# A change to a kernel

A Trainium2 kernel in raw Bass. Each change is traced through the code before it is run; then its result is given, and at the end why.

## The inputs

From the reference program:

~~~python
kernel_name = 'mk_gnn_resnorm_d2_gnn_r8_73b5a0'
~~~

The reference program's inputs, by name, type and shape:

~~~text
x: float32 [12500, 128]
src: int32 [200000]
dst: int32 [200000]
L0_gnn_W_heads: float32 [8, 128, 64]
L0_gnn_a_heads: float32 [8, 128]
L0_gnn_gamma_h: float32 [8, 64]
L0_gnn_beta_h: float32 [8, 64]
L0_gnn_W_out: float32 [512, 128]
L0_gnn_a_out: float32 [256]
L0_gnn_gamma_o: float32 [128]
L0_gnn_beta_o: float32 [128]
L0_gnn_W_res: float32 [128, 128]
L0_gnn_b_res: float32 [128]
L1_gnn_Wl0: float32 [128, 128]
L1_gnn_Wr0: float32 [128, 128]
L1_gnn_b0: float32 [128]
L1_gnn_g0: float32 [128]
L1_gnn_be0: float32 [128]
L1_gnn_rm0: float32 [128]
L1_gnn_rv0: float32 [128]
L1_gnn_Wl1: float32 [128, 128]
L1_gnn_Wr1: float32 [128, 128]
L1_gnn_b1: float32 [128]
L1_gnn_g1: float32 [128]
L1_gnn_be1: float32 [128]
L1_gnn_rm1: float32 [128]
L1_gnn_rv1: float32 [128]
~~~

## The kernel

This version passes the check below. Parts that the changes do not touch are left out, as marked.

~~~python
from contextlib import ExitStack
import numpy as np
import concourse.bass as bass
from concourse import mybir
F32 = mybir.dt.float32
I32 = mybir.dt.int32
I16 = mybir.dt.int16
BF16 = mybir.dt.bfloat16
ALU = mybir.AluOpType
ACT = mybir.ActivationFunctionType
AX = mybir.AxisListType.X
ds = bass.ds
N = 12500
E = 200000
D = 128
H = 8
DH = 64
NP_ = 125
NT = N // NP_
TC = 4
CH = TC * NP_
NC = N // CH
EP = 125
ET = E // EP
TH = 8
PAIRS = TH // 2
SB = ET // (2 * TH)
NPAIR = ET // 2
WIN = 22
NS = 5
SN = N // NS
NV = NS + 1
WHOLE = NS
SW = SN + WIN
NW = N + WIN
HP = H // 2
NFC = SN // CH
# ... lines 38 to 41 left out
SLOPE = 0.2
BN_EPS = 1e-5
LN_EPS = 1e-5
DEN_EPS = 1e-10
TINY = 1.2e-38
BIG = 1e30
class Links:
    def __init__(self, eng, sem, base=0):
        self.eng, self.sem, self.base, self.k = eng, sem, base, 0
    def __call__(self, ins):
        self.k += 1
        ins.then_inc(self.sem, 1)
        self.eng.wait_ge(self.sem, self.base + self.k)
def by_chunk(eng, *stages):
    with eng.Fori(0, NC // 2) as i:
        for stage in stages:
            for u in range(2):
                stage(i * 2, u)
    for stage in stages[:len(stages) * (NC % 2)]:
        stage(NC - 1, 0)
def gnn_kernel(nc, x, src_t, dst_t, dst, W_heads, a_heads, gamma_h, beta_h, W_out, a_out, gamma_o, beta_o,
               W_res, b_res, Wl0, Wr0, b0, g0, be0, rm0, rv0, Wl1, Wr1, b1, g1, be1, rm1, rv1, out):
    ctx = ExitStack()
    with ctx:
        def sb(name, shape, dt=F32):
            return ctx.enter_context(nc.sbuf_tensor(name, shape, dt))
        def psb(name, shape):
            return ctx.enter_context(nc.psum_tensor(name, shape, F32))
        def part(buf, p, at, *dims):
            n = int(np.prod(dims))
            names = "abc"[:len(dims)]
            v = buf[0:p, at:at + n]
            if len(dims) == 1:
                return v
            return v.rearrange(f"p ({' '.join(names)}) -> p {' '.join(names)}", **dict(zip(names, dims)))
        def sem(name):
            return ctx.enter_context(nc.semaphore(name))
        def dram(name, shape, dt=F32):
            return nc.dram_tensor(name, shape, dt).ap()
# ... lines 81 to 91 left out
        acc = sb("acc", [128, H * SW])
        den = sb("den", [3 * H, NW])
# ... lines 94 to 115 left out
        smax = sb("smax", [EP, TH, H])
# ... lines 117 to 120 left out
        ident = sb("ident", [128, 128])
# ... lines 122 to 124 left out
        zeros = sb("zeros", [128, 128])
# ... lines 126 to 151 left out
        col1 = sb("col1", [128, 2 * H])
        amax = sb("amax", [128, H])
        a8 = sb("a8", [H, 1])
        t8 = sb("t8", [H, H])
        nsc = part(acc, NP_, 0, NT, 2 * H)
# ... lines 157 to 169 left out
        NCAND = 2 * NS + NV
# ... lines 171 to 192 left out
        p_den = psc[:, 2, :]
# ... lines 194 to 196 left out
        alone = sem("alone")
# ... lines 198 to 206 left out
        mx_part = sem("mx_part")
        mx_t = sem("mx_t")
# ... lines 209 to 230 left out
        dve_w = sem("dve_w")
        dve_r = sem("dve_r")
        fl_ps = sem("fl_ps")
        fl_sb = sem("fl_sb")
        fl_out = [sem(f"fl_out{i}") for i in range(2)]
        fl_free = sem("fl_free")
        rng_done = sem("rng_done")
        def phase_sems(name, plain, primed=()):
            S = {k: sem(f"{name}_{k}") for k in tuple(plain) + tuple(primed)}
            S["primed"] = [S[k] for k in primed]
            return S
        n_x = phase_sems("n_x", ("in0", "in1", "xps", "row", "out0", "out1"), ("xsb", "mps", "msb", "stored"))
        n_bn = phase_sems("n_bn", ("in0", "in1", "bc"), ("row", "stat"))
        n_msg = phase_sems("n_msg", ("in0", "in1", "bc", "out0", "out1"), ("nrm", "mps", "row", "msb", "stored"))
        n_gn = phase_sems("n_gn", ("bc",), ("row",))
        n_den = [phase_sems(f"n_d{k}", ("cp", "dif", "ex", "parts", "rs"), ("ps", "dn", "tps", "rt")) for k in range(3)]
        n_fin = [phase_sems(f"n_f{k}", ("in0", "in1", "xps", "acp", "var", "std", "row", "own_a", "own_b", "out0", "out1"),
                            ("xsb", "mps", "msb", "stored")) for k in range(3)]
        block = ctx.enter_context(nc.Block())
        ENGINES = 5
        def phase_end(eng, k):
            eng.drain().then_inc(phase, 1)
            eng.wait_ge(phase, ENGINES * k)
        def node_ranges(eng, spec, run, after=None):
            def rounds(s0, v, lo, hi):
                longest = eng.value_load(lohi[0:1, ds(v + 2 * NS, 1)], min_val=1, max_val=N)
                with eng.Fori(0, longest, WIN) as w0:
                    run(s0, v, lo, hi, w0)
            if spec["parts"]:
                with eng.Fori(0, NS) as s:
                    lo = eng.value_load(lohi[0:1, ds(s + NS, 1)], min_val=0, max_val=SB - 1)
                    hi = eng.value_load(lohi[0:1, ds(s, 1)], min_val=1, max_val=SB)
                    rounds(s * SN, s, lo, hi)
                    if after:
                        after(s)
            else:
                rounds(0, WHOLE, 0, SB)
        def halves(eng, lo, hi, nxt, front, main):
            front(lo, 0, True)
            with eng.Fori(lo, hi) as b:
                main(b, 0, lambda: front(b, 1, False))
                eng.reg_mov(nxt, b + 1)
                eng.reg_alu(nxt, nxt, SB - 1, ALU.min)
                ahead = eng.snap(nxt, min_val=0, max_val=SB - 1)
                main(b, 1, lambda: front(ahead, 0, False))
        MAX_ROUNDS = NS * (SN // WIN + 1) + 3 * (N // WIN + 1)
        MAX_BLOCKS = (SB + 1) * MAX_ROUNDS
        MAX_HALVES = 2 * MAX_BLOCKS
        def count(eng, reg, most):
            eng.reg_add(reg, reg, 1)
            return eng.snap(reg, min_val=1, max_val=most)
        def value(eng, reg, most=MAX_HALVES):
            return eng.snap(reg, min_val=1, max_val=most)
# ... lines 284 to 287 left out
        def acc_view(spec):
            return acc8 if spec["heads"] == H else acc[:, 0:NW].rearrange("p (h n) -> p h n", h=1)
        def sums(q, h):
            return psa[:, q, 0:h * WIN]
        NCHUNK = HP * NFC
        def rows_of(table, c):
            return table[ds(c * CH, CH), :].rearrange("(t p) w -> p t w", p=NP_)
        def pool_pass(eng, spec, ni, nk):
# ... lines 296 to 310 left out
            node_ranges(eng, spec, run)
        def pool_store(eng, S, primed, src, table, width):
            def store(e, u):
                eng.wait_ge(S["row"], e + (u + 1 + primed))
                eng.dma_start(rows_of(table, e + u), src[:, u, :, 0:width]).then_inc(S[f"out{u}"], 16)
            def stored(e, u):
                eng.wait_ge(S[f"out{u}"], e * 8 + 16)
                eng.sem_inc(S["stored"], 1)
            by_chunk(eng, store, stored)
        @block.gpsimd
        def _(eng):
# ... lines 322 to 325 left out
            eng.memset(ones[:, :], 1.0).then_inc(cst, 1)
            eng.memset(zeros[:, :], 0.0).then_inc(cst, 1)
            link(eng.memset(ident[:, :], 0.0))
            link(eng.memset(sel[:, :, :], 0.0))
# ... lines 330 to 339 left out
            eng.iota(iota_w[:, :], pattern=[[1, WIN]], base=0, channel_multiplier=0,
                     allow_small_or_imprecise_dtypes=True).then_inc(cst, 1)
            eng.iota(pidx[:, 0:1], pattern=[[0, 1]], base=1, channel_multiplier=1,
                     allow_small_or_imprecise_dtypes=True).then_inc(cst, 1)
            eng.iota(pidx[:, 1:2], pattern=[[0, 1]], base=SB, channel_multiplier=-1,
                     allow_small_or_imprecise_dtypes=True).then_inc(cst, 1)
            eng.sem_inc(adx_ready, 2)
            eng.sem_inc(sums_ps, 2 * PAIRS)
# ... lines 348 to 378 left out
        def sp_pass(eng, spec, regs, bases):
            nb, ni, nf, nxt = regs
            k = spec.get("k")
            def load_idx(half, block_):
                eng.dma_start(idx[:, half * TH:half * TH + TH],
                              src_t[:, ds(block_ * (2 * TH) + half * TH, TH)]).then_inc(idx_in[half], 16)
            def run(s0, v, lo, hi, w0):
                def front(blk, half, first):
                    if not spec["weighted"]:
                        return
                    f = count(eng, nf, MAX_HALVES)
                    eng.load(bases, baser[0:1, ds(v * NPAIR + blk * (2 * PAIRS) + half * PAIRS, PAIRS)])
                    eng.wait_ge(adx_ready, f + 1 if first else f)
                    for q in range(PAIRS):
                        eng.reg_add(bases[q], bases[q], w0)
                        eng.reg_alu(bases[q], bases[q], spec["cols"], ALU.min)
                        at = eng.snap(bases[q], min_val=0, max_val=spec["cols"])
                        eng.dma_start(adw[:, half, q, 0:k], spec["window"][:, ds(at + s0, WIN), :]).then_inc(adw_in[half], 16)
                def main(blk, half, next_front):
                    if half == 0:
                        count(eng, nb, MAX_BLOCKS)
                        eng.reg_add(ni, ni, 1)
                    next_front()
                    eng.reg_mov(nxt[1], blk + 1)
                    eng.reg_alu(nxt[1], nxt[1], SB - 1, ALU.min)
                    eng.wait_ge(rows_in[half], value(eng, nb) * (16 * TH))
                    load_idx(half, eng.snap(nxt[1], min_val=0, max_val=SB - 1))
# ... lines 406 to 412 left out
            def after(s):
                for i in range(NCHUNK):
                    p, ck, u = i % HP, i // HP, i % 2
                    eng.wait_ge(fl_sb, s * NCHUNK + (i + 1 + 2))
                    eng.dma_start(y1_d[p, :, ds(s * SN + ck * CH, CH)], stg[:, u, :]).then_inc(fl_out[u], 16)
                    for k in ([i - 1] if i else []) + ([i] if i == NCHUNK - 1 else []):
                        eng.wait_ge(fl_out[k % 2], s * (16 * NCHUNK // 2) + 16 * (k // 2 + 1))
                        eng.sem_inc(fl_free, 1)
            node_ranges(eng, spec, run, after)
        def sp_node(eng, S, first, second=None):
            def load(e, u):
                eng.wait_ge(S["stored"], e + (u + 1))
                eng.dma_start(xt[:, u, :, :], rows_of(first, e + u)).then_inc(S[f"in{u}"], 16)
                if second is not None:
                    eng.dma_start(ht[:, u, :, :], rows_of(second, e + u)).then_inc(S[f"in{u}"], 16)
            by_chunk(eng, load)
        def chunk(src, at):
            return src[:, :, ds(at, CH)].rearrange("c p n -> p c n")
        @block.sync
        def _(eng):
# ... lines 433 to 438 left out
            def load(dst_, src_, **kw):
                eng.dma_start(dst_, src_, **kw).then_inc(sp_in, 16)
                n_in[0] += 1
            def store(dst_, src_):
                eng.dma_start(dst_, src_).then_inc(sp_out, 16)
                n_out[0] += 1
            def store_windows(table, k):
                for r in range(3):
                    store(table[r, 0:N, :].rearrange("(t p) c -> p t c", p=NP_), nw3[:, :, r * k:(r + 1) * k])
                    store(table[r, N:NW, :], nw3[0:WIN, 0, r * k:(r + 1) * k])
# ... lines 449 to 476 left out
            def load_chunk(e, u):
                eng.wait_ge(n_bn["stat"], e + (u + 1))
                eng.dma_start(y1[:, u, :, :], chunk(y1_d, (e + u) * CH)).then_inc(n_bn[f"in{u}"], 16)
# ... lines 480 to 482 left out
            def load_again(e, u):
                eng.wait_ge(n_msg["mps"], e + (u + 1))
                eng.dma_start(y1[:, u, :, :], chunk(y1_d, (e + u) * CH)).then_inc(n_msg[f"in{u}"], 16)
# ... lines 486 to 501 left out
            def sage_weights(Wl, Wr, vectors):
                load(w_a[:, :], Wl)
                load(w_b[:, :], Wr)
                for i, vec in enumerate(vectors):
                    load(vrow[:, i, :], vec.rearrange("(o n) -> o n", o=1).to_broadcast([128, D]))
                eng.wait_ge(sp_in, 16 * n_in[0])
# ... lines 508 to 518 left out
        LOADS_T = 16 * 13
# ... lines 520 to 523 left out
        def act_pass(eng, spec, nf, nm, nxt):
            h = spec["heads"]
            def front(blk, half, first):
                f = count(eng, nf, MAX_HALVES)
                eng.wait_ge(oht_ps, f)
                eng.activation(oht[:, :, :], p_oht[0:3 * WIN, :, 0:EP], ACT.Copy).then_inc(oht_sb, 1)
            def main(blk, half, next_front):
                m = count(eng, nm, MAX_HALVES)
                eng.wait_ge(exp_arg, m)
                eng.activation(wgt[:, half, :, 0:h], s_d[:, :, 0:h], ACT.Exp).then_inc(wgt_ready, 1)
                next_front()
            def after(s):
                for i in range(NCHUNK):
                    u = i % 2
                    eng.wait_ge(fl_ps, s * NCHUNK + (i + 1))
                    eng.wait_ge(fl_free, s * NCHUNK + (i + 1))
                    eng.activation(stg[:, u, :], psa[:, u, 0:CH], ACT.Copy).then_inc(fl_sb, 1)
            node_ranges(eng, spec, lambda s0, v, lo, hi, w0: halves(eng, lo, hi, nxt, front, main), after)
        def act_den(eng, S, h):
            def copy(e, u):
                eng.wait_ge(S["ps"], e + (u + 1))
                eng.activation(dslot[0:h, u, :], den[0:h, ds((e + u) * CH, CH)], ACT.Copy).then_inc(S["cp"], 1)
            by_chunk(eng, copy)
        def act_reciprocals(eng, S, h):
            eng.wait_ge(S["dif"], 1)
            eng.activation(rest[:, 0:NT * h], rest[:, 0:NT * h], ACT.Exp, scale=-1.0).then_inc(S["ex"], 1)
            eng.wait_ge(S["parts"], 1)
            def chunk_parts(e, u):
                eng.wait_ge(S["tps"], e + (u + 1))
                eng.activation(rslot[:, u, :, 0:3 * h], rparts[:, ds((e + u) * TC, TC), 0:3 * h],
                               ACT.Copy).then_inc(S["rs"], 1)
            def turned(e, u):
                eng.wait_ge(S["tps"], e + (u + 3))
                eng.activation(recT[0:3 * h, ds((e + u) * CH, CH)].rearrange("p (t n) -> p t n", t=TC),
                               p_turn[u][0:3 * h, 0:TC, 0:NP_], ACT.Copy).then_inc(S["rt"], 1)
            by_chunk(eng, chunk_parts, turned)
        def act_node(eng, S, affine, norm):
            def copies(e, u):
                eng.wait_ge(S["mps"], e + (u + 1))
                cols = acc[:, ds((e + u) * CH, CH)]
                if affine:
                    ins = eng.activation(aT[:, u, :], cols, ACT.Identity, bias=shf[:, 0:1], scale=scl[:, 0:1])
                else:
                    ins = eng.activation(aT[:, u, :], cols, ACT.Copy)
                ins.then_inc(S["acp"], 1)
                eng.wait_ge(S["xps"], e + (u + 1))
                eng.activation(xT[:, u, :], psc[:, u, 0:CH], ACT.Copy).then_inc(S["xsb"], 1)
            def deviation(e, u):
                eng.wait_ge(S["var"], e + (u + 1))
                eng.activation(lnr[:, u, :], lnr[:, u, :], ACT.Sqrt).then_inc(S["std"], 1)
            by_chunk(eng, copies, *([deviation] if norm else []))
        def act_sqrt(eng, ap, k):
            eng.wait_ge(sqrt_arg, k)
            eng.activation(ap, ap, ACT.Sqrt).then_inc(sqrt_done, 1)
        @block.scalar
        def _(eng):
# ... lines 580 to 583 left out
            eng.activation(identb[:, :], ident[:, :], ACT.Copy)
            eng.activation(selb[:, :, :], sel[:, :, :], ACT.Copy)
            eng.activation(onesb[:, :], ones[0:3, 0:128], ACT.Copy)
            phase_end(eng, 1)
            S = n_x
            def copy_x(e, u):
                eng.wait_ge(S["mps"], e + (u + 1))
                eng.wait_ge(S["xps"], e + (u + 1))
                eng.activation(xT[:, u, :], psc[:, u, 0:CH], ACT.Copy).then_inc(S["xsb"], 1)
            by_chunk(eng, copy_x)
            phase_end(eng, 2)
            act_pass(eng, G0, nf, nm, nxt)
            phase_end(eng, 3)
            act_den(eng, n_den[0], H)
            act_reciprocals(eng, n_den[0], H)
            act_sqrt(eng, scl[:, :], 1)
            phase_end(eng, 4)
            S = n_msg
            def copy_rows(e, u):
                eng.wait_ge(S["mps"], e + (u + 3))
                eng.wait_ge(S["stored"], e + (u + 1))
                products = psa[0:NP_, 2 * u:2 * u + 2, 0:2 * (D + 2)].rearrange("p a (b k) -> p a b k", b=2)
                eng.activation(nsc[:, ds((e + u) * TC, TC), 0:2].rearrange("p (a b) k -> p a b k", a=2),
                               products[:, :, :, D:D + 2], ACT.Copy).then_inc(S["msb"], 1)
                eng.activation(rowb[:, u, :, 0:D + 1].rearrange("p (a b) k -> p a b k", a=2),
                               products[:, :, :, 0:D + 1], ACT.Copy).then_inc(S["row"], 1)
            by_chunk(eng, copy_rows)
            phase_end(eng, 5)
            act_pass(eng, G1, nf, nm, nxt)
            phase_end(eng, 6)
            act_den(eng, n_den[1], 1)
            act_reciprocals(eng, n_den[1], 1)
            act_sqrt(eng, scl[:, 0:1], 2)
            phase_end(eng, 7)
            act_node(eng, n_fin[0], True, True)
            phase_end(eng, 8)
            phase_end(eng, 9)
            act_den(eng, n_den[2], 1)
            act_sqrt(eng, vrow[:, 4, :], 3)
            phase_end(eng, 10)
            act_node(eng, n_fin[1], False, False)
            phase_end(eng, 11)
            phase_end(eng, 12)
            act_sqrt(eng, vrow[:, 4, :], 4)
            phase_end(eng, 13)
            act_node(eng, n_fin[2], False, True)
            phase_end(eng, 14)
        nwins = []
        def pe_pass(eng, spec, regs):
            nb, nf, nm, nk, nxt = regs
            h, k = spec["heads"], spec.get("k")
            def front(blk, half, first):
                count(eng, nf, MAX_HALVES)
                if not spec["weighted"]:
                    return
                eng.wait_ge(ohb_ready, value(eng, nf))
                for j in range(TH):
                    last = eng.transpose(p_oht[0:3 * WIN, j, 0:EP], ohb[:, half, j, :], identb[0:EP, 0:EP])
                last.then_inc(oht_ps, 1)
                if first:
                    scores(half)
            def scores(half):
                f = value(eng, nf)
                eng.wait_ge(oht_sb, f)
                count(eng, nwins[half], MAX_HALVES)
                eng.wait_ge(adw_in[half], value(eng, nwins[half]) * (16 * PAIRS))
                for j in range(TH):
                    last = eng.matmul(p_adx[0:EP, j * k:(j + 1) * k], oht[:, j, :], adw[:, half, j // 2, 0:k],
                                      start=True, stop=True)
                last.then_inc(adx_ready, 1)
# ... lines 654 to 682 left out
            def after(s):
                eng.wait_ge(rng_done, s + 1)
                for i in range(NCHUNK):
                    p, ck, u = i % HP, i // HP, i % 2
                    eng.wait_ge(fl_sb, s * NCHUNK + (i + 1))
                    for r in range(2):
                        last = eng.matmul(psa[:, u, 0:CH], wz[:, 2 * p + r, :],
                                          acc8[:, 2 * p + r, ck * CH:(ck + 1) * CH], start=(r == 0), stop=(r == 1))
                    last.then_inc(fl_ps, 1)
                eng.wait_ge(fl_sb, (s + 1) * NCHUNK + 2)
            def run(s0, v, lo, hi, w0):
                kk = count(eng, nk, MAX_HALVES)
                eng.wait_ge(sums_used, kk * PAIRS + PAIRS)
                if spec["count"]:
                    eng.matmul(p_dens[1][0:h, 0:PAIRS * WIN], zeros[:, 0:h], ones[:, 0:PAIRS * WIN],
                               start=True, stop=True)
                for q in range(PAIRS):
                    eng.matmul(sums(q, h), zeros[:, :], ones[:, 0:h * WIN], start=True, stop=True).then_inc(sums_ps, 1)
                halves(eng, lo, hi, nxt, front, main)
            node_ranges(eng, spec, run, after)
        def pe_max(eng, h, k):
            eng.wait_ge(mx_part, k)
            eng.transpose(p_den[0:h, 0:EP], col1[0:EP, 0:h], ident[0:EP, 0:EP]).then_inc(mx_t, 1)
            eng.wait_ge(mx_diag, k)
            eng.matmul(p_adx[:, 0:h], ones[0:h, 0:128], t8[0:h, 0:h], start=True, stop=True).then_inc(mx_bc, 1)
        def pe_den(eng, S, h):
            def turn(e, u):
                eng.wait_ge(S["dn"], e + (u + 1))
                eng.wait_ge(S["cp"], e + (u + 1))
                eng.sem_inc(alone, 1)
                for t in range(TC):
                    last = eng.transpose(psa[0:NP_, u, t * h:(t + 1) * h], dslot[0:h, u, t * NP_:(t + 1) * NP_],
                                         ident[0:h, 0:h])
                last.then_inc(S["ps"], 1)
            by_chunk(eng, turn)
        def pe_reciprocals(eng, S, h):
            def turn(e, u):
                eng.wait_ge(S["rt"], e + (u + 1))
                eng.wait_ge(S["rs"], e + (u + 1))
                for t in range(TC):
                    last = eng.transpose(p_turn[u][0:3 * h, t, 0:NP_], rslot[:, u, t, 0:3 * h], identb[0:NP_, 0:NP_])
                last.then_inc(S["tps"], 1)
            by_chunk(eng, turn)
            eng.wait_ge(S["rt"], NC + 2)
            eng.sem_inc(alone, 1)
        def pe_transpose(eng, S, tile, loads):
            def stage(e, u):
                eng.wait_ge(S[f"in{u}"], e * (8 * loads) + 16 * loads)
                eng.wait_ge(S["xsb"], e + (u + 1))
                for t in range(TC):
                    last = eng.transpose(psc[:, u, t * NP_:(t + 1) * NP_], tile[:, u, t, :], ident[0:NP_, 0:NP_])
                last.then_inc(S["xps"], 1)
            return stage
        def pe_node(eng, S, tile, loads, left_w, right_w, bias, split):
            def products(e, u):
                eng.wait_ge(S["msb"], e + (u + 1))
                eng.wait_ge(S["acp"], e + (u + 1))
                eng.wait_ge(S["xsb"], e + (u + 3))
                for t in range(TC):
                    o = psa[0:NP_, u, t * D:(t + 1) * D]
                    cols = slice(t * NP_, (t + 1) * NP_)
                    left_o = psa[0:NP_, 2 + u, t * D:(t + 1) * D] if split else o
                    eng.matmul(left_o, aT[:, u, cols], left_w, start=True, stop=split)
                    eng.matmul(o, xT[:, u, cols], right_w, start=split, stop=False)
                    last = eng.matmul(o, ones[0:1, 0:NP_], bias, start=False, stop=True)
                last.then_inc(S["mps"], 1)
            by_chunk(eng, pe_transpose(eng, S, tile, loads), products)
        @block.tensor
        def _(eng):
# ... lines 752 to 756 left out
            eng.wait_ge(cand_ready, 1)
            eng.transpose(p_den[0:NCAND, 0:SB], cand[:, :], ident[0:SB, 0:SB]).then_inc(cand_t, 1)
            eng.wait_ge(lh_col, 1)
            eng.matmul(p_adx[0:1, 0:NCAND], ccol[:, 0:1], ident[0:NCAND, 0:NCAND], start=True, stop=True).then_inc(lh_row, 1)
            phase_end(eng, 1)
            S = n_x
            def node_scores(e, u):
                eng.wait_ge(S["msb"], e + (u + 1))
                eng.wait_ge(S["xsb"], e + (u + 3))
                for t in range(TC):
                    last = eng.matmul(psa[0:NP_, u, t * 2 * H:(t + 1) * 2 * H], xT[:, u, t * NP_:(t + 1) * NP_],
                                      wa[:, :], start=True, stop=True)
                last.then_inc(S["mps"], 1)
            by_chunk(eng, pe_transpose(eng, S, xt, 1), node_scores)
            eng.wait_ge(S["xsb"], NC + 2)
            pe_max(eng, H, 1)
            phase_end(eng, 2)
            pe_pass(eng, G0, regs)
            phase_end(eng, 3)
            pe_max(eng, H, 2)
            pe_den(eng, n_den[0], H)
            pe_reciprocals(eng, n_den[0], H)
            def spread_chunk(banks, e, u):
                for p in range(HP):
                    last = eng.matmul(banks[:, p, 0:CH], selb[:, p, :], recT[:, ds((e + u) * CH, CH)],
                                      start=True, stop=True)
                return last
            def spread_heads(e, u):
                eng.wait_ge(n_bn["row"], e + (u + 1))
                spread_chunk((psa, psc)[u], e, u).then_inc(n_bn["bc"], 1)
# ... lines 787 to 792 left out
            S = n_msg
            def spread_again(e, u):
                eng.wait_ge(S["nrm"], e + (u + 2))
                spread_chunk(psc, e, u).then_inc(S["bc"], 1)
            def messages(e, u):
                eng.wait_ge(S["nrm"], e + (u + 3))
                eng.wait_ge(S["row"], e + (u + 1))
                for t in range(TC):
                    o = psa[0:NP_, 2 * u + t // 2, (t % 2) * (D + 2):(t % 2 + 1) * (D + 2)]
                    for p in range(HP):
                        eng.matmul(o, y1[:, u, p, t * NP_:(t + 1) * NP_], wob[:, p, :], start=(p == 0), stop=False)
                    last = eng.matmul(o, ones[0:1, 0:NP_], brow[:, :], start=False, stop=True)
                last.then_inc(S["mps"], 1)
            by_chunk(eng, spread_again, messages)
            pe_max(eng, 1, 3)
            phase_end(eng, 5)
            pe_pass(eng, G1, regs)
            phase_end(eng, 6)
            pe_max(eng, 1, 4)
            pe_den(eng, n_den[1], 1)
            pe_reciprocals(eng, n_den[1], 1)
            def spread_row(e, u):
                eng.wait_ge(n_gn["row"], e + (u + 1))
                eng.matmul(psa[:, u, 0:CH], onesb[:, :], recT[0:3, ds((e + u) * CH, CH)],
                           start=True, stop=True).then_inc(n_gn["bc"], 1)
            by_chunk(eng, spread_row)
            phase_end(eng, 7)
            pe_node(eng, n_fin[0], xt, 1, ident[:, :], w_a[:, :], bres[:, :], False)
            phase_end(eng, 8)
            pe_pass(eng, S0, regs)
# ... lines 823 to 833 left out
            def __init__(self, eng, sem_, reg):
                self.eng, self.sem, self.reg, self.k = eng, sem_, reg, 0
                self.base = eng.snap(reg, min_val=0, max_val=16 * MAX_HALVES)
            def __call__(self, ins):
                self.k += 1
                ins.then_inc(self.sem, 1)
                self.eng.wait_ge(self.sem, self.base + self.k)
            def end(self):
                self.eng.reg_add(self.reg, self.reg, self.k)
        def dve_pass(eng, spec, regs, bases):
# ... lines 844 to 846 left out
            def pairs(ap):
                return ap.rearrange("p (q i) -> p q i", i=2)
            def run(s0, v, lo, hi, w0):
                def base_at(blk, half):
                    return ds(v * NPAIR + blk * (2 * PAIRS) + half * PAIRS, PAIRS)
# ... lines 852 to 895 left out
                    def weighted_onehots(q):
                        if q == 0:
                            eng.wait_ge(wgt_ready, m)
                        two = slice(2 * q, 2 * q + 2)
                        eng.tensor_tensor(rhs[:, half, two, 0:h * WIN].rearrange("p t (h j) -> p t h j", h=h),
                                          oh[:, half, two, :].unsqueeze(2).to_broadcast([EP, 2, h, WIN]),
                                          wgt[:, half, two, 0:h].unsqueeze(3).to_broadcast([EP, 2, h, WIN]),
                                          ALU.mult).then_inc(rhs_ready, 1)
                    add_sums(1 - half, weighted_onehots)
                    set_bases(blk, half)
                def set_bases(blk, half):
                    eng.load(bases, baser[0:1, base_at(blk, half)])
                    for q in range(PAIRS):
                        eng.reg_add(bases[q], bases[q], w0)
                        eng.reg_alu(bases[q], bases[q], spec["cols"], ALU.min)
                def add_sums(half, before=None):
                    kk = count(eng, nk, MAX_HALVES)
                    link = DynLinks(eng, dve_w, nl)
# ... lines 914 to 934 left out
            def after(s):
                link = Links(eng, dve_r, s * (NCHUNK + 3))
                link(eng.tensor_scalar(s1col[:, :], s1col[:, :], float(SN), None, ALU.add))
                link(eng.memset(roff[:, :], 0.0))
                eng.sem_inc(rng_done, 1)
                for i in range(NCHUNK):
                    p, ck = i % HP, i // HP
                    eng.wait_ge(fl_ps, s * NCHUNK + (i + 1))
                    end = SW if ck == NFC - 1 else (ck + 1) * CH
                    link(eng.memset(acc8[:, 2 * p:2 * p + 2, ck * CH:end], 0.0))
                link(eng.tensor_scalar(den[0:H, ds(s * SN + SN, WIN)], ones[0:H, 0:WIN], 0.0, None, ALU.mult))
                eng.sem_inc(alone, 1)
            node_ranges(eng, spec, run, after)
        @block.vector
        def _(eng):
            regs = [eng.alloc_register(f"{n}_dve") for n in ("nb", "nf", "nm", "nk", "nxt", "nl")]
            bases = [eng.alloc_register(f"base_dve{q}") for q in range(PAIRS)]
            for r in regs:
                eng.reg_mov(r, 0)
            link = Links(eng, dve_l)
            ts, tt = eng.tensor_scalar, eng.tensor_tensor
            def dve_max(h, src, k):
                eng.tensor_reduce(col1[0:EP, 0:h], src.rearrange("p m h -> p h m"), axis=AX, op=ALU.max).then_inc(mx_part, 1)
                eng.wait_ge(mx_t, k)
                link(eng.tensor_reduce(a8[0:h, :], p_den[0:h, 0:EP], axis=AX, op=ALU.max))
                ts(t8[0:h, 0:h], ident[0:h, 0:h], a8[0:h, 0:1], None, ALU.mult).then_inc(mx_diag, 1)
                eng.wait_ge(mx_bc, k)
                link(eng.tensor_copy(amax[:, 0:h], p_adx[:, 0:h]))
            def window_rows(h):
                sc, k = nsc[:, :, h:2 * h], 2 * h + 1
                link(tt(nlr[:, :, 0:h], sc, amax[0:NP_, 0:h].unsqueeze(1).to_broadcast([NP_, NT, h]), ALU.add))
                link(eng.scalar_tensor_tensor(nwin[:, :, h:2 * h], nlr[:, :, 0:h], SLOPE, nlr[:, :, 0:h], ALU.mult, ALU.max))
                link(eng.tensor_copy(nwin[:, :, 0:h], sc))
                link(eng.tensor_copy(bnode[:, 0:NT * h].rearrange("p (t h) -> p t h", h=h), nwin[:, :, h:2 * h]))
                link(eng.memset(nwin[:, :, 2 * h:2 * h + 1], 1.0))
                rest = nwin[:, :, 0:k]
                for r in range(3):
                    link(eng.tensor_copy(nw3[:, :, r * k:(r + 1) * k], rest))
                    if r < 2:
                        link(tt(nres[:, :, 0:k], rest, nw3[:, :, r * k:(r + 1) * k], ALU.subtract))
                        rest = nres[:, :, 0:k]
                eng.sem_inc(win_ready, 1)
            def clear_sums(cols_den):
                link(eng.memset(acc[:, :], 0.0))
                if cols_den:
                    link(eng.memset(den[:, :], 0.0))
            eng.wait_ge(cst, 8)
            eng.wait_ge(sp_in, LOADS_1)
            link(eng.tensor_copy(dstf[:, :], dsti))
            link(eng.tensor_copy(pairs_f, pairs_i))
            by_pair = pairs_f.rearrange("p (q n) -> p q n", n=2 * EP)
            link(eng.tensor_reduce(gmin[:, :], by_pair, axis=AX, op=ALU.min))
            link(eng.tensor_reduce(gmax[:, :], by_pair, axis=AX, op=ALU.max))
            for v in range(NV):
                s0, s1 = (0, N) if v == WHOLE else (v * SN, (v + 1) * SN)
                link(ts(tb_b[:, v, :], gmin[:, :], float(s0), float(s1), ALU.max, ALU.min))
                link(ts(tb_r[:, v, :], tb_b[:, v, :], float(-s0), None, ALU.add))
                link(ts(tb_e[:, v, :], gmax[:, :], float(s1 - 1), None, ALU.min))
# ... lines 993 to 1006 left out
            eng.wait_ge(cand_t, 1)
            eng.tensor_reduce(ccol[:, :], p_den[0:NCAND, 0:SB], axis=AX, op=ALU.max).then_inc(lh_col, 1)
            eng.wait_ge(lh_row, 1)
            link(eng.tensor_copy(lh[:, :], p_adx[0:1, 0:NCAND]))
# ... lines 1011 to 1023 left out
            for r in range(2):
                pv = prod.rearrange("p (c j) -> p c j", c=HP)
                link(tt(pv, woa[:, :, 0:D], ao_bc[:, r, :].unsqueeze(1).to_broadcast([128, HP, D]), ALU.mult))
                link(eng.tensor_reduce(woa[:, :, D + r], pv, axis=AX, op=ALU.add))
            link(eng.memset(smax[:, :, :], -BIG))
            link(eng.memset(s1col[:, :], float(SN)))
            link(eng.memset(roff[:, :], 0.0))
            eng.wait_ge(sp_in, LOADS_T)
            link(eng.tensor_copy(basef[:, :, :].rearrange("p v q -> p (v q)"), basei))
            phase_end(eng, 1)
            S = n_x
            def score_rows(e, u):
                eng.wait_ge(S[f"in{u}"], e * 8 + 16)
                eng.tensor_copy(rowb[:, u, :, 0:D], xt[:, u, :, :])
                eng.wait_ge(S["mps"], e + (u + 3))
                sc = psa[0:NP_, u, 0:TC * 2 * H].rearrange("p (t k) -> p t k", t=TC)
                eng.tensor_copy(rowb[:, u, :, D:D + H], sc[:, :, 0:H]).then_inc(S["row"], 1)
                eng.tensor_copy(nsc[:, ds((e + u) * TC, TC), :], sc).then_inc(S["msb"], 1)
            by_chunk(eng, score_rows)
            eng.wait_ge(S["msb"], NC + 2)
            dve_max(H, nsc[:, :, 0:H], 1)
            window_rows(H)
            phase_end(eng, 2)
            clear_sums(True)
            dve_pass(eng, G0, regs, bases)
            phase_end(eng, 3)
            dve_max(H, smax[:, :, :], 2)
            def denominators(S, h):
                def keep(e, u):
                    eng.wait_ge(S["ps"], e + (u + 3))
                    ts(dnode[:, ds((e + u) * (TC * h), TC * h)], psa[0:NP_, u, 0:TC * h], 1.0, None,
                       ALU.mult).then_inc(S["dn"], 1)
                by_chunk(eng, keep)
                eng.wait_ge(S["dn"], NC + 2)
                eng.sem_inc(alone, 1)
            def reciprocals(S, h, loads):
                def by_node(buf):
                    return buf[:, 0:NT * h].rearrange("p (t h) -> p t h", h=h)
                eng.wait_ge(sp_in, loads)
                link(tt(by_node(rest), by_node(bnode), amax[0:NP_, 0:h].unsqueeze(1).to_broadcast([NP_, NT, h]),
                        ALU.subtract))
                eng.sem_inc(S["dif"], 1)
                eng.wait_ge(S["ex"], 1)
                dn = dnode[:, 0:NT * h]
                link(eng.scalar_tensor_tensor(dn, rest[:, 0:NT * h], DEN_EPS, dn, ALU.mult, ALU.add))
                link(ts(dn, dn, TINY, None, ALU.max))
                link(eng.reciprocal(dn, dn))
                left = by_node(dnode)
                for r in range(3):
                    part_r = rparts[:, :, r * h:(r + 1) * h]
                    link(eng.tensor_copy(part_r, left))
                    if r < 2:
                        link(tt(by_node(rest), left, part_r, ALU.subtract))
                        left = by_node(rest)
                eng.sem_inc(S["parts"], 1)
            denominators(n_den[0], H)
            reciprocals(n_den[0], H, LOADS_4)
            def normalise_heads(e, u):
                S = n_bn
                eng.wait_ge(S[f"in{u}"], e * 8 + 16)
                eng.wait_ge(S["bc"], e + (u + 1))
                yv = y1[:, u, :, :]
                tt(yv, yv, (psa, psc)[u][:, :, 0:CH], ALU.mult).then_inc(S["row"], 1)
                eng.wait_ge(S["row"], e + (u + 3))
                for p in range(HP):
                    last = eng.bn_stats(stats[:, p, ds(e + u, 1), :].rearrange("p o k -> p (o k)"), y1[:, u, p, :])
                last.then_inc(S["stat"], 1)
# ... lines 1091 to 1094 left out
            def inverse_sqrt(out_, var, eps, k):
                link(ts(out_, var, eps, None, ALU.add))
                eng.sem_inc(sqrt_arg, 1)
                eng.wait_ge(sqrt_done, k)
                link(eng.reciprocal(out_, out_))
            def batch_norm(n, gamma, beta, k):
                for p in range(n):
                    link(eng.bn_aggr(mv[:, p, :], stats[:, p, :, :].rearrange("p c k -> p (c k)")))
                inverse_sqrt(scl[:, 0:n], mv[:, 0:n, 1], BN_EPS, k)
                link(tt(scl[:, 0:n], scl[:, 0:n], gamma, ALU.mult))
                link(tt(shf[:, 0:n], mv[:, 0:n, 0], scl[:, 0:n], ALU.mult))
                link(tt(shf[:, 0:n], beta, shf[:, 0:n], ALU.subtract))
# ... lines 1107 to 1110 left out
            eng.wait_ge(bias_ps, 1)
            link(eng.tensor_copy(brow[:, :], p_den[0:1, 0:D + 2]))
            phase_end(eng, 4)
            S = n_msg
            def normalise_again(e, u):
                eng.wait_ge(S[f"in{u}"], e * 8 + 16)
                eng.wait_ge(S["bc"], e + (u + 1))
                yv = y1[:, u, :, :]
                tt(yv, yv, psc[:, :, 0:CH], ALU.mult).then_inc(S["nrm"], 1)
            by_chunk(eng, normalise_again)
            eng.wait_ge(S["msb"], NC + 2)
            dve_max(1, nsc[:, :, 0:1], 3)
            window_rows(1)
            phase_end(eng, 5)
            clear_sums(True)
            link(eng.memset(smax[:, :, :], -BIG))
            link(eng.memset(s1col[:, :], float(N)))
            link(eng.memset(roff[:, :], 0.0))
            dve_pass(eng, G1, regs, bases)
            phase_end(eng, 6)
            dve_max(1, smax[:, :, 0:1], 4)
            denominators(n_den[1], 1)
            reciprocals(n_den[1], 1, LOADS_7)
            def normalise(e, u):
                S = n_gn
                eng.wait_ge(S["bc"], e + (u + 1))
                cols = acc[:, ds((e + u) * CH, CH)]
                tt(cols, cols, psa[:, u, 0:CH], ALU.mult).then_inc(S["row"], 1)
                eng.wait_ge(S["row"], e + (u + 3))
                eng.bn_stats(stats[:, 0, ds(e + u, 1), :].rearrange("p o k -> p (o k)"), cols)
# ... lines 1141 to 1146 left out
            def product(bank):
                return psa[0:NP_, bank, 0:TC * D].rearrange("p (t n) -> p t n", t=TC)
            def means_and_rest(own, e, u):
                z = zt[:, u, :, :]
                own(tt(z, product(2 + u), rcnt[:, ds((e + u) * TC, TC)].unsqueeze(2).to_broadcast([NP_, TC, D]), ALU.mult))
                own(tt(z, z, product(u), ALU.add))
            def layer_norm(S, split):
                def centre(e, u):
                    own = Links(eng, S["own_a"], (e + u) * (6 if split else 4))
                    eng.wait_ge(S["mps"], e + (u + 3))
                    eng.wait_ge(S["stored"], e + (u + 1))
                    z = zt[:, u, :, :]
                    if split:
                        means_and_rest(own, e, u)
                    own(tt(z, z if split else product(u), xt[:, u, :, :], ALU.add))
                    eng.sem_inc(S["msb"], 1)
                    for t in range(TC):
                        last = eng.bn_stats(lnst[:, u, t, :], zt[:, u, t, :])
                    own(last)
                    eng.sem_inc(alone, 1)
                    for t in range(TC):
                        last = eng.bn_aggr(lnmv[:, u, t, :], lnst[:, u, t, :])
                    own(last)
                    own(ts(lnr[:, u, :], lnmv[:, u, :, 1], LN_EPS, None, ALU.add))
                    eng.sem_inc(S["var"], 1)
                def scale(e, u):
                    own = Links(eng, S["own_b"], (e + u) * 2)
                    eng.wait_ge(S["std"], e + (u + 1))
                    own(eng.reciprocal(lnr[:, u, :], lnr[:, u, :]))
                    for t in range(TC):
                        z = zt[:, u, t, :]
                        last = ts(z, z, lnmv[:, u, t, 0:1], lnr[:, u, t:t + 1], ALU.subtract, ALU.mult)
                    own(last)
                    eng.sem_inc(S["row"], 1)
                by_chunk(eng, centre, scale)
            layer_norm(n_fin[0], False)
            phase_end(eng, 8)
            clear_sums(True)
            link(eng.memset(roff[:, :], 0.0))
            dve_pass(eng, S0, regs, bases)
            phase_end(eng, 9)
            def fold(loads, k):
                eng.wait_ge(sp_in, loads)
                b_, g_, be_, rm_, rv_ = (vrow[:, i, :] for i in range(5))
                inverse_sqrt(rv_, rv_, BN_EPS, k)
                link(tt(g_, g_, rv_, ALU.mult))
                link(tt(w_a[:, :], w_a[:, :], g_, ALU.mult))
                link(tt(w_b[:, :], w_b[:, :], g_, ALU.mult))
                link(tt(b_, b_, rm_, ALU.subtract))
                link(tt(b_, b_, g_, ALU.mult))
                link(tt(brow[:, 0:D], b_[0:1, :], be_[0:1, :], ALU.add))
# ... lines 1198 to 1202 left out
            S = n_fin[1]
            def relu(e, u):
                eng.wait_ge(S["mps"], e + (u + 3))
                eng.wait_ge(S["stored"], e + (u + 1))
                own = Links(eng, S["own_a"], (e + u) * 2)
                means_and_rest(own, e, u)
                eng.sem_inc(S["msb"], 1)
                ts(zt[:, u, :, :], zt[:, u, :, :], 0.0, None, ALU.max).then_inc(S["row"], 1)
            by_chunk(eng, relu)
            phase_end(eng, 11)
            clear_sums(False)
            link(eng.memset(roff[:, :], 0.0))
            dve_pass(eng, S1, regs, bases)
            phase_end(eng, 12)
            fold(LOADS_13, 4)
            phase_end(eng, 13)
            layer_norm(n_fin[2], True)
            phase_end(eng, 14)
def kernel(x, src, dst, **weights):
    import concourse.bacc as bacc
    from concourse.bass_utils import run_bass_kernel_spmd
    def by_tile(a):
        return np.ascontiguousarray(np.asarray(a).reshape(ET, EP).T)
    w = {k.split("gnn_")[0] + k.split("gnn_")[1]: np.asarray(v) for k, v in weights.items()}
    arrays = {
        "x": np.asarray(x), "src_t": by_tile(src), "dst_t": by_tile(dst), "dst": np.asarray(dst),
        "W_heads": w["L0_W_heads"], "a_heads": w["L0_a_heads"], "gamma_h": w["L0_gamma_h"], "beta_h": w["L0_beta_h"],
        "W_out": w["L0_W_out"], "a_out": w["L0_a_out"], "gamma_o": w["L0_gamma_o"], "beta_o": w["L0_beta_o"],
        "W_res": w["L0_W_res"], "b_res": w["L0_b_res"],
    }
    for i in range(2):
        arrays[f"Wl{i}"] = w[f"L1_Wl{i}"].T
        arrays[f"Wr{i}"] = w[f"L1_Wr{i}"].T
        for k in ("b", "g", "be", "rm", "rv"):
            arrays[f"{k}{i}"] = w[f"L1_{k}{i}"]
    nc = bacc.Bacc("TRN2", target_bir_lowering=False, num_devices=1)
    feeds, args = {}, {}
    for name, a in arrays.items():
        a = np.ascontiguousarray(a)
        feeds[f"in_{name}"] = a
        args[name] = nc.dram_tensor(f"in_{name}", a.shape, mybir.dt.from_np(a.dtype), kind="ExternalInput").ap()
    args["out"] = nc.dram_tensor("out_0", (N, D), F32, kind="ExternalOutput").ap()
    gnn_kernel(nc, **args)
    return run_bass_kernel_spmd(nc, [feeds], core_ids=[0]).results[0]["out_0"]
~~~

## The check

Each version is built for the chip and then run in the instruction-level simulator with its race detector on. The run must end, and the outputs must be finite and agree with the reference within bounds. A version can fail by a data race, a semaphore race, a deadlock, NaN or inf, wrong values, a read of memory that it has not written, or a refusal by the build. The simulator fills memory that was never written with NaN and refuses most reads of bytes that still belong to an earlier tile.

## Change 1, to the kernel above

~~~diff
--- before.py
+++ after.py
@@ -20,11 +20,12 @@
 TC = 4
 CH = TC * NP_
 NC = N // CH
-EP = 125
-ET = E // EP
+EP = 128
 TH = 8
 PAIRS = TH // 2
-SB = ET // (2 * TH)
+SB = -(-E // (2 * TH * EP))
+ET = SB * 2 * TH
+NOWHERE = 2 * N
 NPAIR = ET // 2
 WIN = 22
 NS = 5
@@ -234,6 +235,7 @@
         fl_sb = sem("fl_sb")
         fl_out = [sem(f"fl_out{i}") for i in range(2)]
         fl_free = sem("fl_free")
+        den_clear = sem("den_clear")
         rng_done = sem("rng_done")
         def phase_sems(name, plain, primed=()):
             S = {k: sem(f"{name}_{k}") for k in tuple(plain) + tuple(primed)}
@@ -421,7 +423,7 @@
             node_ranges(eng, spec, run, after)
         def sp_node(eng, S, first, second=None):
             def load(e, u):
-                eng.wait_ge(S["stored"], e + (u + 1))
+                eng.wait_ge(S["msb"], e + (u + 1))
                 eng.dma_start(xt[:, u, :, :], rows_of(first, e + u)).then_inc(S[f"in{u}"], 16)
                 if second is not None:
                     eng.dma_start(ht[:, u, :, :], rows_of(second, e + u)).then_inc(S[f"in{u}"], 16)
@@ -539,6 +541,8 @@
                     eng.wait_ge(fl_free, s * NCHUNK + (i + 1))
                     eng.activation(stg[:, u, :], psa[:, u, 0:CH], ACT.Copy).then_inc(fl_sb, 1)
             node_ranges(eng, spec, lambda s0, v, lo, hi, w0: halves(eng, lo, hi, nxt, front, main), after)
+        def act_clear(eng, h):
+            eng.activation(den[0:h, :], zeros[0:h, 0:1].to_broadcast([h, NW]), ACT.Copy).then_inc(den_clear, 1)
         def act_den(eng, S, h):
             def copy(e, u):
                 eng.wait_ge(S["ps"], e + (u + 1))
@@ -592,6 +596,7 @@
                 eng.activation(xT[:, u, :], psc[:, u, 0:CH], ACT.Copy).then_inc(S["xsb"], 1)
             by_chunk(eng, copy_x)
             phase_end(eng, 2)
+            act_clear(eng, H)
             act_pass(eng, G0, nf, nm, nxt)
             phase_end(eng, 3)
             act_den(eng, n_den[0], H)
@@ -609,6 +614,7 @@
                                products[:, :, :, 0:D + 1], ACT.Copy).then_inc(S["row"], 1)
             by_chunk(eng, copy_rows)
             phase_end(eng, 5)
+            act_clear(eng, 1)
             act_pass(eng, G1, nf, nm, nxt)
             phase_end(eng, 6)
             act_den(eng, n_den[1], 1)
@@ -617,6 +623,7 @@
             phase_end(eng, 7)
             act_node(eng, n_fin[0], True, True)
             phase_end(eng, 8)
+            act_clear(eng, 1)
             phase_end(eng, 9)
             act_den(eng, n_den[2], 1)
             act_sqrt(eng, vrow[:, 4, :], 3)
@@ -700,9 +707,9 @@
                     eng.matmul(sums(q, h), zeros[:, :], ones[:, 0:h * WIN], start=True, stop=True).then_inc(sums_ps, 1)
                 halves(eng, lo, hi, nxt, front, main)
             node_ranges(eng, spec, run, after)
-        def pe_max(eng, h, k):
+        def pe_max(eng, h, k, parts):
             eng.wait_ge(mx_part, k)
-            eng.transpose(p_den[0:h, 0:EP], col1[0:EP, 0:h], ident[0:EP, 0:EP]).then_inc(mx_t, 1)
+            eng.transpose(p_den[0:h, 0:parts], col1[0:parts, 0:h], ident[0:parts, 0:parts]).then_inc(mx_t, 1)
             eng.wait_ge(mx_diag, k)
             eng.matmul(p_adx[:, 0:h], ones[0:h, 0:128], t8[0:h, 0:h], start=True, stop=True).then_inc(mx_bc, 1)
         def pe_den(eng, S, h):
@@ -769,11 +776,11 @@
                 last.then_inc(S["mps"], 1)
             by_chunk(eng, pe_transpose(eng, S, xt, 1), node_scores)
             eng.wait_ge(S["xsb"], NC + 2)
-            pe_max(eng, H, 1)
+            pe_max(eng, H, 1, NP_)
             phase_end(eng, 2)
             pe_pass(eng, G0, regs)
             phase_end(eng, 3)
-            pe_max(eng, H, 2)
+            pe_max(eng, H, 2, EP)
             pe_den(eng, n_den[0], H)
             pe_reciprocals(eng, n_den[0], H)
             def spread_chunk(banks, e, u):
@@ -804,11 +811,11 @@
                     last = eng.matmul(o, ones[0:1, 0:NP_], brow[:, :], start=False, stop=True)
                 last.then_inc(S["mps"], 1)
             by_chunk(eng, spread_again, messages)
-            pe_max(eng, 1, 3)
+            pe_max(eng, 1, 3, NP_)
             phase_end(eng, 5)
             pe_pass(eng, G1, regs)
             phase_end(eng, 6)
-            pe_max(eng, 1, 4)
+            pe_max(eng, 1, 4, EP)
             pe_den(eng, n_den[1], 1)
             pe_reciprocals(eng, n_den[1], 1)
             def spread_row(e, u):
@@ -953,10 +960,10 @@
                 eng.reg_mov(r, 0)
             link = Links(eng, dve_l)
             ts, tt = eng.tensor_scalar, eng.tensor_tensor
-            def dve_max(h, src, k):
-                eng.tensor_reduce(col1[0:EP, 0:h], src.rearrange("p m h -> p h m"), axis=AX, op=ALU.max).then_inc(mx_part, 1)
+            def dve_max(h, src, k, parts):
+                eng.tensor_reduce(col1[0:parts, 0:h], src.rearrange("p m h -> p h m"), axis=AX, op=ALU.max).then_inc(mx_part, 1)
                 eng.wait_ge(mx_t, k)
-                link(eng.tensor_reduce(a8[0:h, :], p_den[0:h, 0:EP], axis=AX, op=ALU.max))
+                link(eng.tensor_reduce(a8[0:h, :], p_den[0:h, 0:parts], axis=AX, op=ALU.max))
                 ts(t8[0:h, 0:h], ident[0:h, 0:h], a8[0:h, 0:1], None, ALU.mult).then_inc(mx_diag, 1)
                 eng.wait_ge(mx_bc, k)
                 link(eng.tensor_copy(amax[:, 0:h], p_adx[:, 0:h]))
@@ -974,10 +981,11 @@
                         link(tt(nres[:, :, 0:k], rest, nw3[:, :, r * k:(r + 1) * k], ALU.subtract))
                         rest = nres[:, :, 0:k]
                 eng.sem_inc(win_ready, 1)
-            def clear_sums(cols_den):
-                link(eng.memset(acc[:, :], 0.0))
-                if cols_den:
-                    link(eng.memset(den[:, :], 0.0))
+            def clear_sums(columns, k=None):
+                link(eng.memset(acc[:, 0:columns], 0.0))
+                if k:
+                    eng.wait_ge(den_clear, k)
+                    eng.sem_inc(alone, 1)
             eng.wait_ge(cst, 8)
             eng.wait_ge(sp_in, LOADS_1)
             link(eng.tensor_copy(dstf[:, :], dsti))
@@ -1034,6 +1042,7 @@
             S = n_x
             def score_rows(e, u):
                 eng.wait_ge(S[f"in{u}"], e * 8 + 16)
+                eng.wait_ge(S["stored"], e + (u + 1))
                 eng.tensor_copy(rowb[:, u, :, 0:D], xt[:, u, :, :])
                 eng.wait_ge(S["mps"], e + (u + 3))
                 sc = psa[0:NP_, u, 0:TC * 2 * H].rearrange("p (t k) -> p t k", t=TC)
@@ -1041,13 +1050,13 @@
                 eng.tensor_copy(nsc[:, ds((e + u) * TC, TC), :], sc).then_inc(S["msb"], 1)
             by_chunk(eng, score_rows)
             eng.wait_ge(S["msb"], NC + 2)
-            dve_max(H, nsc[:, :, 0:H], 1)
+            dve_max(H, nsc[:, :, 0:H], 1, NP_)
             window_rows(H)
             phase_end(eng, 2)
-            clear_sums(True)
+            clear_sums(H * SW, 1)
             dve_pass(eng, G0, regs, bases)
             phase_end(eng, 3)
-            dve_max(H, smax[:, :, :], 2)
+            dve_max(H, smax[:, :, :], 2, EP)
             def denominators(S, h):
                 def keep(e, u):
                     eng.wait_ge(S["ps"], e + (u + 3))
@@ -1119,16 +1128,16 @@
                 tt(yv, yv, psc[:, :, 0:CH], ALU.mult).then_inc(S["nrm"], 1)
             by_chunk(eng, normalise_again)
             eng.wait_ge(S["msb"], NC + 2)
-            dve_max(1, nsc[:, :, 0:1], 3)
+            dve_max(1, nsc[:, :, 0:1], 3, NP_)
             window_rows(1)
             phase_end(eng, 5)
-            clear_sums(True)
+            clear_sums(NW, 2)
             link(eng.memset(smax[:, :, :], -BIG))
             link(eng.memset(s1col[:, :], float(N)))
             link(eng.memset(roff[:, :], 0.0))
             dve_pass(eng, G1, regs, bases)
             phase_end(eng, 6)
-            dve_max(1, smax[:, :, 0:1], 4)
+            dve_max(1, smax[:, :, 0:1], 4, EP)
             denominators(n_den[1], 1)
             reciprocals(n_den[1], 1, LOADS_7)
             def normalise(e, u):
@@ -1181,7 +1190,7 @@
                 by_chunk(eng, centre, scale)
             layer_norm(n_fin[0], False)
             phase_end(eng, 8)
-            clear_sums(True)
+            clear_sums(NW, 3)
             link(eng.memset(roff[:, :], 0.0))
             dve_pass(eng, S0, regs, bases)
             phase_end(eng, 9)
@@ -1210,7 +1219,7 @@
                 ts(zt[:, u, :, :], zt[:, u, :, :], 0.0, None, ALU.max).then_inc(S["row"], 1)
             by_chunk(eng, relu)
             phase_end(eng, 11)
-            clear_sums(False)
+            clear_sums(NW)
             link(eng.memset(roff[:, :], 0.0))
             dve_pass(eng, S1, regs, bases)
             phase_end(eng, 12)
@@ -1221,11 +1230,14 @@
 def kernel(x, src, dst, **weights):
     import concourse.bacc as bacc
     from concourse.bass_utils import run_bass_kernel_spmd
+    def whole_blocks(a, filler):
+        return np.pad(np.asarray(a), (0, ET * EP - E), constant_values=filler)
     def by_tile(a):
-        return np.ascontiguousarray(np.asarray(a).reshape(ET, EP).T)
+        return np.ascontiguousarray(a.reshape(ET, EP).T)
+    src, dst = whole_blocks(src, 0), whole_blocks(dst, NOWHERE)
     w = {k.split("gnn_")[0] + k.split("gnn_")[1]: np.asarray(v) for k, v in weights.items()}
     arrays = {
-        "x": np.asarray(x), "src_t": by_tile(src), "dst_t": by_tile(dst), "dst": np.asarray(dst),
+        "x": np.asarray(x), "src_t": by_tile(src), "dst_t": by_tile(dst), "dst": dst,
         "W_heads": w["L0_W_heads"], "a_heads": w["L0_a_heads"], "gamma_h": w["L0_gamma_h"], "beta_h": w["L0_beta_h"],
         "W_out": w["L0_W_out"], "a_out": w["L0_a_out"], "gamma_o": w["L0_gamma_o"], "beta_o": w["L0_beta_o"],
         "W_res": w["L0_W_res"], "b_res": w["L0_b_res"],
~~~

### Trace

1. Hunks in diff order.
 - Constants: `EP = 128`, `SB = -(-E // (2 * TH * EP))`, `ET = SB * 2 * TH`, new `NOWHERE = 2 * N`. These touch every edge tile.
 - New semaphore `den_clear`.
 - `sp_node`: the load of `xt`/`ht` waits on `S["msb"]` instead of `S["stored"]`.
 - New `act_clear`, writing `den[0:h, :]` from `zeros`. It is called after phases 2, 5 and 8 on ScalarE.
 - `pe_max` and `dve_max` take `parts`: `NP_` for node scores, `EP` for `smax`.
 - `clear_sums(columns, k)`: clears `acc[:, 0:columns]`, then waits on `den_clear`.
 - `score_rows` gains a wait on `S["stored"]`.
 - Host: `src` padded with 0 and `dst` with `NOWHERE`, before tiling.

2. Edge counts. 2 * 8 * 128 = 2048 edges per block; 200000 / 2048 = 97.66, so `SB` = 98, `ET` = 1568, `NPAIR` = 784 = 98 * 8. The padded length is 1568 * 128 = 200704, so 704 fillers lie in the last block, which holds 1344 real edges. At 256 edges per pair the block has five full real pairs, one pair with 64 real edges and 192 fillers, and two pairs of only fillers. In `base_at`, the last block and half give offset 97 * 8 + 4 = 780 with 4 values, ending at 784: inside.

3. Can a filler reach a sum? For a filler-only pair, `ts(tb_b..., float(s0), float(s1), ALU.max, ALU.min)` gives `s1`, and `tb_e` is `s1 - 1`, an empty span. Under `WHOLE` the base is 12500. The registers clamp to `spec["cols"]`, whose value is not printed. `store_windows` does write `table[r, N:NW, :]`, so a 22-row window starting at 12500 is backed. A range pass already meets such pairs wherever a pair lies beyond its range.
 For the one-hot, the filler's relative index is at least 25000 minus a base of at most 12500 minus `w0`. It reaches 0..21 only if `w0` nears 12500, which needs a base near 0 instead, since `longest` is a span measured from the pair's base. The one-hot row is therefore zero, and the 1.0 in column `2 * h` of the window rows reads as zero for that edge. How that flag enters the score is in omitted lines. `src` filler 0 gathers a real row, so the gather is in bounds and finite.

4. Mixed pair: does it widen the rounds? `gmax` 25000 is clamped to `s1 - 1`; in the last range it becomes 12499. The span is 12499 minus the first real destination plus one, at most the `max_val=N` of `longest`. An extra round would only add zeros. Values 25000 and below are exact in fp32, and would also fit 16-bit signed integers.

5. Shapes with 128 edge partitions. `smax`, `col1` and `ident` have 128 rows where needed. `p_oht[0:3 * WIN, j, 0:EP]` uses 66 partitions; the tensor's allocation is not printed. A j-stride of 128 columns over 8 tiles makes 4096 bytes in fp32 or 2048 in bf16, so no tile straddles a 2 KiB bank. `ident[0:SB, 0:SB]` is 98 square. Free-axis growth is 3 columns per tile against 32 columns fewer of `ET`: small. How `dst` is viewed in its load is omitted.

6. Maxima. Calls 1 and 3 reduce `nsc`, which has `NP_` = 125 partitions, into `col1[0:125, ...]`; PE transposes with `parts` = `NP_`. Calls 2 and 4 reduce `smax` with 128 on both engines. Does any call disagree? PE: `H,1,NP_`, `H,2,EP`, `1,3,NP_`, `1,4,EP`; DVE matches each, and the indices passed to `mx_t` are unchanged. No stale row 125..127 of `col1` is read in calls 1 and 3.

7. `act_clear` operands. The input is `zeros[0:h, 0:1].to_broadcast([h, NW])`, 12522 elements with step 0; the Trainium skill page on ScalarE gives a free-dimension limit of 64K in SBUF. Who writes `zeros`? GpSimd, `eng.memset(zeros[:, :], 0.0)`, before its drain at phase 1; ScalarE reads after `phase_end(eng, 2)`.

8. Order around `den`. ScalarE writes after the phase barrier, which drains every engine, so earlier readers and writers of `den` are done. DVE executes `eng.wait_ge(den_clear, k)` before `dve_pass`. Values: after phase 2 the count becomes 1 and DVE waits 1; after phase 5, 2 and 2; after phase 8, 3 and 3. No second clear can be issued before DVE passed the previous wait, because a phase barrier lies between. `clear_sums(NW)` in S1 does not wait on `den_clear`, as its `k` is None; the old call there did not clear `den` either.

9. Rows of `den` no longer cleared: 8..23 for G0 and 1..23 later. Is one read? `act_den` reads `den[0:h, ...]`, with h = 8, 1 and 1. The printed tail write is `den[0:H, ds(s * SN + SN, WIN)]`. Should `recT` share this storage, its rows `0:3 * h` are written over all 12500 columns by `turned` before the spreads read them: 24 rows for h = 8, and `recT[0:3, ...]` for h = 1. The accumulation lines are in `add_sums`, omitted; the visible count matmul output has rows `0:h`. No printed line reads an uncleared row.

10. `acc`: G0 passes 8 * 2522 = 20176 columns, the whole tensor. The others use `acc[:, 0:NW]`, exactly the range of the one-head `acc_view`. Readers `ds((e + u) * CH, CH)` end at 12500. Closed for the printed reads.

11. `sp_node` in n_x. `msb` is primed to 2, as the end wait `NC + 2` shows. The load of chunk 2 waits `msb` >= 3, meaning chunk 0's `nsc` copy is complete. DVE's read of `xt` precedes that copy in its strict FIFO, and the `mps` wait lies between them: `mps` of chunk 0 follows PE's wait on `xsb`, which follows the transposes that read `xt`. A last trip, chunk 24, waits 25, which is chunk 22. `in0` also stays single-flight: chunk 2's increments start only after DVE and PE passed their chunk 0 waits.
 Is `rowb` still protected, now that loads run ahead of stores? Yes: `eng.wait_ge(S["stored"], e + (u + 1))` stands before the first `rowb` write, and chunk 2 requires 3, the completion of store 0. Pool signals store 0 without needing chunk 2, since its stages run as store 0, store 1, stored 0, stored 1. That also rules out a cycle.

12. `sp_node` in n_fin. In `centre`, `own(tt(z, ..., xt..., ALU.add))` waits for the read to complete before `eng.sem_inc(S["msb"], 1)`. PE's transposes of the tile precede `mps`, on which `centre` waited. In `relu`, `mps` likewise precedes `msb`, and DVE does not read `xt`. Could `zt` be overwritten before its store? Both stages keep `eng.wait_ge(S["stored"], e + (u + 1))` before the first `zt` write. `psc` reuse is still held by `xsb`, and `psa` by `msb` in `products`. `lnr` and `lnmv` remain tied by `own` and `std`: chunk 2's `centre` follows chunk 0's `scale` in the DVE stream.

13. Weighing. No printed line leaves an access unordered, a count unmet or a buffer unwritten. The riskiest new access is the earlier refill of `xt`, closed by `msb` coming after both readers and by the added `stored` wait guarding `rowb`. The residual risk is in omitted lines that use `EP`, `SB` or `den` rows above `h`. The forecast is a pass.

Verdict before the run: it passes the check (chance of passing: 81 in 100).

### Result

The version passed the check.

## Why change 1 passed

A near version failed with a data race:

~~~text
RaceCondition: Single-core race (core 0)
WRITE(acc) without proper synchronization with prior op READ(acc) that updates n_x_out0 to 16, but this WRITE only waited on n_x_out0 >= 0. The prior op is SDMA packets on SWDGE queue 0 (qPoolDynamic) engines 0,1,2,3,4 (#0 on engine 0).
Prior Instruction I-149 :  PL DMACopy out=[dt.float32@t_gat0_set:R[Pool_tmp_147][[136, 125], [17000, 4], [1, 136]], R64[Pool_bcreg1_lo:Pool_bcreg1_hi]] in=[dt.float32@acc_set+14592:[[20176, 125], [136, 4], [1, 136]], R64[Pool_bcreg1_lo:Pool_bcreg1_hi]] queue=qPoolDynamic mode=Copy oob_is_err=True cce_op=AluOpType.bypass single_packet=False ant_dge_precooked=False  update:S[n_x_out0]+=16
[cut]
~~~

From that version to this one:

~~~diff
--- before.py
+++ after.py
@@ -1043,4 +1043,5 @@
             def score_rows(e, u):
                 eng.wait_ge(S[f"in{u}"], e * 8 + 16)
+                eng.wait_ge(S["stored"], e + (u + 1))
                 eng.tensor_copy(rowb[:, u, :, 0:D], xt[:, u, :, :])
                 eng.wait_ge(S["mps"], e + (u + 3))
~~~

The place that could most easily break is `rowb` in the node-score phase. The load's wait becomes `eng.wait_ge(S["msb"], e + (u + 1))`, so `xt` may refill before Pool's store of `rowb` has finished. Before the change, the load waited on `S["stored"]`. The later `in{u}` wait therefore also proved that the slot's previous store had landed, which protected the `rowb` write.

What now keeps it right is `eng.wait_ge(S["stored"], e + (u + 1))`, ahead of both `rowb` copies. With `stored` primed to 2, chunk 2 needs 3. Pool adds that increment only after `eng.wait_ge(S[f"out{u}"], e * 8 + 16)`.

The near version lacked exactly that line. Its message names a Pool DMACopy that reads `acc` into `t_gat0_set` and updates `n_x_out0`, and a later WRITE that waited only on `n_x_out0 >= 0`. The 4 by 136 shape matches `TC` by `D + H`, so `rowb` evidently lies in the `acc` storage. The cut message does not print the writing instruction; likely it is the first `rowb` copy, when slot 0 is reused.

The rule comes from the message and the DMA page of the Trainium skill: of a DMA's completion counts, only the full one shows that all its data has landed, and so that its source may be overwritten. The early `xt` refill itself is held by `msb`, which follows both readers.

On a chip. No chip run of this version is shown, and a pass in the simulator leaves that open.

The trace in hindsight. Step 11 decided it: it asked whether `rowb` stays protected once loads run ahead of stores, and closed this with the added `stored` wait, chunk 2 needing 3. The near version's race confirms that line. No conclusion is shown false, but one reason in step 3 does not hold: `longest` is loaded once per `v`, outside the loop over pairs, so `w0` for a filler pair is not bounded by that pair's own span. Steps 3 and 5 lean on left-out lines for the one-hot, `cols` and the `p_oht` allocation; step 9 supposes shared storage for `recT` and leaves `add_sums` unseen. The pass settles for the simulator, on this input, the doubts about fillers, 128-partition shapes and uncleared `den` rows.

To carry over. When a buffer's refill wait is moved to an earlier signal, list every other buffer the old wait protected through the load's semaphore, and check that each overwrite of a DMA's source still waits for that DMA's completion.
